# A change to a kernel

A Trainium2 kernel in Tile. Each change is traced through the code before it is run; then its result is given, and at the end why.

## The inputs

The reference program's inputs, by name, type and shape:

~~~text
L0_attn_x: float32 [4, 512, 256]
L0_attn_W_K: float32 [16, 128, 256]
L0_attn_W_Q: float32 [16, 128, 256]
L0_attn_W_V: float32 [16, 128, 256]
L0_attn_W_O: float32 [256, 2048]
L0_ffn_down_w: float32 [256, 128]
L0_ffn_down_b: float32 [128]
L0_ffn_up_w: float32 [128, 256]
L0_ffn_up_b: float32 [256]
L0_ffn_router_w: float32 [256, 8]
L0_ffn_router_b: float32 [8]
L0_ffn_shared_w1: float32 [128, 128]
L0_ffn_shared_b1: float32 [128]
L0_ffn_shared_w2: float32 [128, 128]
L0_ffn_shared_b2: float32 [128]
L0_ffn_core_w: float32 [256, 256]
L0_ffn_core_b: float32 [256]
L0_ffn_e0_w1: float32 [128, 128]
L0_ffn_e0_b1: float32 [128]
L0_ffn_e0_w2: float32 [128, 128]
L0_ffn_e0_b2: float32 [128]
L0_ffn_e1_w1: float32 [128, 256]
L0_ffn_e1_b1: float32 [256]
L0_ffn_e1_w2: float32 [256, 128]
L0_ffn_e1_b2: float32 [128]
L0_ffn_e2_w1: float32 [128, 384]
L0_ffn_e2_b1: float32 [384]
L0_ffn_e2_w2: float32 [384, 128]
L0_ffn_e2_b2: float32 [128]
L0_ffn_e3_w1: float32 [128, 512]
L0_ffn_e3_b1: float32 [512]
L0_ffn_e3_w2: float32 [512, 128]
L0_ffn_e3_b2: float32 [128]
L0_ffn_e4_w1: float32 [128, 128]
L0_ffn_e4_b1: float32 [128]
L0_ffn_e4_w2: float32 [128, 128]
L0_ffn_e4_b2: float32 [128]
L0_ffn_e5_w1: float32 [128, 256]
L0_ffn_e5_b1: float32 [256]
L0_ffn_e5_w2: float32 [256, 128]
L0_ffn_e5_b2: float32 [128]
L0_ffn_e6_w1: float32 [128, 384]
L0_ffn_e6_b1: float32 [384]
L0_ffn_e6_w2: float32 [384, 128]
L0_ffn_e6_b2: float32 [128]
L0_ffn_e7_w1: float32 [128, 512]
L0_ffn_e7_b1: float32 [512]
L0_ffn_e7_w2: float32 [512, 128]
L0_ffn_e7_b2: float32 [128]
L0_c: float32 [4, 256]
L0_wmod: float32 [256, 1536]
~~~

## The kernel

This version passes the check below. Parts that the changes do not touch are left out, as marked.

~~~python
from contextlib import ExitStack
import numpy as np
import concourse.bass as bass
import concourse.tile as tile
from concourse import mybir
from concourse.bass import ts
from concourse.masks import make_causal_mask, make_identity
# ... lines 8 to 13 stand in the diff
PSUM = bass.MemoryType.PSUM
P = 128
B, S, D = 4, 512, 256
H, DH = 16, 128
NT = S // P
DC = D // P
HG = 4
NG = H // HG
L = 128
HID = (128, 256, 384, 512, 128, 256, 384, 512)
E = len(HID)
# ... lines 25 to 30 stand in the diff
U_W1, U_W2, U_LAST, U_CORE, U_DOWN = 0, 5, 10, 11, 12
UP_AT = 2 * P
C_B1, C_B2, C_DOWN = 0, NCH + 1, NCH + 1 + E + 1
C_END = C_DOWN + 1
R_UP, R_CORE, R_ROUTER, R_COST, R_DESC = 0, D, 2 * D, 2 * D + E, 2 * D + 2 * E
R_END = R_DESC + E
E_AT = (256, 0, 384, 768)
E_STEP = 384
E_END = 1280
R = 32
NB = P // R
PAIR_AT = (0, 4, 7, 9)
PAIRS = 10
# ... lines 44 to 49 stand in the diff
    tc: tile.TileContext,
    x: bass.AP,
    wqk: bass.AP,
    wv: bass.AP,
    wo: bass.AP,
    wf: bass.AP,
    router: bass.AP,
    cols: bass.AP,
    rows: bass.AP,
    c_t: bass.AP,
    wmod: bass.AP,
    out: bass.AP,
):
    nc = tc.nc
    const = ctx.enter_context(tc.tile_pool(name="const", bufs=1))
    work = ctx.enter_context(tc.tile_pool(name="work", bufs=2))
    small = ctx.enter_context(tc.tile_pool(name="small", bufs=2))
    psum = ctx.enter_context(tc.tile_pool(name="psum", bufs=2, space=PSUM))
    dram = ctx.enter_context(tc.tile_pool(name="dram", bufs=1, space=bass.MemoryType.DRAM))
    def mm3(o, w, m, start: bool, stop: bool):
        (wh, wl), (mh, ml) = w, m
        nc.tensor.matmul(o, lhsT=wl, rhs=mh, start=start, stop=False)
        nc.tensor.matmul(o, lhsT=wh, rhs=ml, start=False, stop=False)
        nc.tensor.matmul(o, lhsT=wh, rhs=mh, start=False, stop=stop)
    def f32(a: bass.AP) -> bass.AP:
# ... lines 75 to 88 stand in the diff
    def load_x(b: int):
# ... lines 90 to 96 stand in the diff
        nc.sync.dma_start(st, src)
        if tag == "wu":
            u = const.tile([P, 2, 512], F32R, tag=tag, name=nm, bufs=10)
        else:
            u = work.tile([P, 2, 512], F32R, tag=tag, name=nm)
# ... lines 102 to 135 stand in the diff
    nc.vector.memset(mask[:, : NT - 1, :], 0.0)
    make_causal_mask(nc, mask[:, NT - 1, :], mask_val=MASKED)
    maskf = mask.rearrange("p t k -> p (t k)")
    def spread(k: int, n: int) -> bass.AP:
        return ident[:n, k : k + 1].to_broadcast([n, P])
    sc_e = small.tile([P, DC, B], F32, tag="silu_e", name="sc_e")
    nc.scalar.activation(sc_e, cT, AF.Exp, scale=-1.0)
    sc_d = small.tile([P, DC, B], F32, tag="silu_d", name="sc_d")
    nc.vector.tensor_scalar(sc_d, sc_e, 1.0, None, ALU.add)
    sc_r = small.tile([P, DC, B], F32, tag="silu_r", name="sc_r")
# ... lines 146 to 187 stand in the diff
            pg, lhsT=spread(b, B), rhs=gates[:, which, :], start=True, stop=True
        )
        t = const.tile([P, D], F32, tag=f"gate{b}", name=f"gate_{b}_{which}")
        nc.scalar.copy(t, pg)
        return t
    def normed(b: int, which: int):
        st = small.tile([P, NT, 6], F32, tag="st", name=f"st_{b}_{which}")
        mv = small.tile([P, NT, 2], F32, tag="mv", name=f"mv_{b}_{which}")
        for t in range(NT):
            nc.vector.bn_stats(st[:, t, :], xs[b][:, t, :])
# ... lines 198 to 212 stand in the diff
                xn[:, :, t, :],
                xs[b][:, t, :].rearrange("p (c d) -> p c d", c=DC),
                mv[:, t, 0:1],
                rstd[:, t : t + 1],
                ALU.subtract,
                ALU.mult,
            )
        return xn
    def modulated(b: int, which: int, xn):
        hF = xn.rearrange("p c t d -> p c (t d)")
        hi = const.tile([P, DC, S], F32R, tag=f"hTh{b}", name=f"hTh_{b}_{which}")
        lo = const.tile([P, DC, S], F32R, tag=f"hTl{b}", name=f"hTl_{b}_{which}")
        for c in range(DC):
# ... lines 226 to 297 stand in the diff
        tot = small.tile([P, NT], F32, tag="tot", name=f"tot_{b}_{h}", bufs=4)
        inv = small.tile([P, NT], F32, tag="inv", name=f"inv_{b}_{h}", bufs=4)
        for t in range(NT):
            n = (t + 1) * P
            ps = psum.tile([P, S], F32, tag="sc", name=f"ps_{b}_{h}_{t}")
            if t == 0:
                nc.tensor.matmul(ps[:, :n], lhsT=q[0], rhs=k[0], start=True, stop=True)
            else:
                at = ts(t - 1, P)
                mm3(ps[:, :n], (q[1][:, at], q[2][:, at]), (k[1][:, :n], k[2][:, :n]), True, True)
            et = e[:, E_AT[t] : E_AT[t] + n]
            nc.vector.tensor_tensor_reduce(
                out=et,
                in0=ps[:, :n],
                in1=maskf[:, S - n :],
                scale=-SCALE,
                scalar=BIG,
                op0=ALU.add,
                op1=ALU.min,
                accum_out=nm[:, t : t + 1],
            )
# ... lines 319 to 329 stand in the diff
        to = tb.rearrange("p i (n r) -> p n i r", r=R)
        nc.vector.transpose(to[:, 0], blocks[:, E_AT[0] // P])
        for c in range(NT):
            t = max(c, 1)
            n = NT - t
            first = PAIR_AT[c] + t - c
            at, step = E_AT[t] // P + c, E_STEP // P
            nc.vector.transpose(
                to[:, first : first + n], blocks[:, at : at + (n - 1) * step + 1 : step]
            )
        moved = dram.tile([NB, R, NB, X], F32, tag="moved", name=f"moved_{b}_{h}")
# ... lines 341 to 344 left out
        aT = work.tile([P, NB, X], F32, tag="aT", name=f"aT_{b}_{h}", bufs=3)
        nc.sync.dma_start(aT, moved.rearrange("i s a x -> (i s) a x"))
        return aT
    def parted(b: int, h: int, aT):
        hi = work.tile([P, NB, X_LAST], F32R, tag="aTh", name=f"aTh_{b}_{h}")
        full = aT[:, :, :X_LAST]
        nc.scalar.copy(hi, full)
        lo = full.bitcast(F32R)
        rest(nc.gpsimd, lo, full, hi)
        return hi, lo, aT[:, :, X_LAST:]
    def mixed(b: int, h: int, aT):
        hi, lo, last = aT
        vh, vl, vf = vs[b, h // 2]
        d = ts(h % 2, DH)
        pz = psum.tile([P, NB, NT, R], F32, tag="av", name=f"pz_{b}_{h}", bufs=1)
        for c in range(NT - 1):
            s = slice(PAIR_AT[c] * R, PAIR_AT[c + 1] * R)
            mm3(pz[:, :, c:, :], (vh[:, c, d], vl[:, c, d]), (hi[:, :, s], lo[:, :, s]), c == 0, False)
        nc.tensor.matmul(pz[:, :, NT - 1, :], lhsT=vf[:, d], rhs=last, start=False, stop=True)
        zh = work.tile([P, S], F32R, tag="zh", name=f"zh_{b}_{h}", bufs=3)
        zl = work.tile([P, S], F32R, tag="zl", name=f"zl_{b}_{h}", bufs=3)
        by_block = "p (t a r) -> p a t r"
        nc.scalar.copy(zh.rearrange(by_block, a=NB, r=R), pz)
        rest(
            nc.vector,
            zl.rearrange(by_block, a=NB, r=R),
            pz,
            zh.rearrange(by_block, a=NB, r=R),
        )
        return zh, zl
    def pair(a: bass.AP) -> bass.AP:
        return a.unsqueeze(1).to_broadcast([P, 2, a.shape[-1]])
    outs: dict[tuple[int, int], list] = {}
    def project_out(b: int, h: int, z):
        g, j = h // HG, h % HG
        if j == 0:
            outs[b, g] = [
                psum.tile([P, 2, D], F32, tag=f"po{u}", name=f"po_{b}_{g}_{u}", bufs=1)
                for u in range(NT // 2)
            ]
        for u, po in enumerate(outs[b, g]):
            for t in range(2):
                tok = ts(2 * u + t, P)
                mm3(
                    po[:, t, :],
                    (z[0][:, tok], z[1][:, tok]),
                    part(wo_u[h // 2], (h % 2) * D, D),
                    j == 0 and t == 0,
                    j == HG - 1 and t == 1,
                )
            if j == HG - 1:
                tmp = work.tile([P, 2, D], F32, tag="tmp", name=f"tmp_{b}_{g}_{u}")
                nc.vector.tensor_tensor(tmp, po, pair(gate_a[b]), ALU.mult)
                xu = xs[b][:, 2 * u : 2 * u + 2, :]
                nc.gpsimd.tensor_tensor(xu, xu, tmp, ALU.add)
    def each(a: bass.AP) -> bass.AP:
# ... lines 401 to 423 stand in the diff
        nc.scalar.activation(lg, lg, AF.Exp)
        nc.vector.tensor_reduce(sm, lg, AX.X, ALU.add)
        nc.vector.reciprocal(sm, sm)
        nc.vector.tensor_tensor(lg, lg, each(sm), ALU.mult)
        def top(nm):
            m, s, first, hot = t2("m" + nm), t3("s" + nm), t2("f" + nm), t3("h" + nm)
            nc.vector.tensor_reduce(m, lg, AX.X, ALU.max)
            nc.vector.tensor_tensor(s, lg, each(m), ALU.is_equal)
            nc.vector.tensor_tensor(s, s, row(R_DESC), ALU.mult)
            nc.vector.tensor_reduce(first, s, AX.X, ALU.max)
            nc.vector.tensor_tensor(hot, s, each(first), ALU.is_equal)
# ... lines 435 to 440 left out
        nc.scalar.activation(g2, g2, AF.Exp)
        nc.vector.tensor_scalar(g1, g2, 1.0, None, ALU.add)
        nc.vector.reciprocal(g1, g1)
        nc.vector.tensor_mul(g2, g2, g1)
        nc.vector.tensor_tensor(hot1, hot1, each(g1), ALU.mult)
        nc.vector.tensor_tensor(hot2, hot2, each(g2), ALU.mult)
        nc.vector.tensor_tensor(hot1, hot1, hot2, ALU.add)
        gt = small.tile([P, NT, 2, E], F32, tag="r_gt", name=f"r_gt_{b}", bufs=B)
        hi = gt[:, :, 0, :].bitcast(F32R)
        nc.vector.tensor_copy(hi, hot1)
        rest(nc.vector, gt[:, :, 1, :], hot1, hi)
        return gt
# ... lines 453 to 462 stand in the diff
    ]
# ... lines 464 to 492 stand in the diff
            else:
                start_batch(b + 1)
        if b == 0 and h < HG:
            if h + 2 < HG:
                wqk_u[h + 2] = load_unit(wqk[h + 2], f"wqk{h + 2}")
            if h == 0:
# ... lines 499 to 506 stand in the diff
        waiting.append((b, h, turned(b, h, e)))
        if b == B - 1 and h + HG < H:
            wqk_u[h + HG] = load_unit(wqk[h + HG], f"wqk{h + HG}")
            if h % 2 == 0:
                wv_u[(h + HG) // 2] = load_unit(wv[(h + HG) // 2], f"wv{(h + HG) // 2}")
        if b == 0 and h >= HG and h % 2 == 0:
# ... lines 513 to 534 stand in the diff
        )
    def w2(i: int):
# ... lines 537 to 626 stand in the diff
                    rhs=gT,
                    start=True,
                    stop=True,
                )
                spreads[e] = work.tile([P, S], F32, tag="tmp", name=f"spread_{b}_{e}")
# ... lines 632 to 684 stand in the diff
    a = {k.removeprefix("L0_"): np.asarray(v) for k, v in inputs.items()}
    def chunked(w):
        return w.reshape(-1, P, w.shape[1]).transpose(1, 0, 2).reshape(P, -1)
    def heads(w):
        return w.reshape(H, DH, DC, P).transpose(0, 3, 2, 1)
    q, k, v = (heads(a[f"attn_W_{n}"]) for n in "QKV")
    firsts = [a[f"ffn_e{e}_w1"] for e in range(E)] + [a["ffn_shared_w1"]]
    seconds = [a[f"ffn_e{e}_w2"] for e in range(E)] + [a["ffn_shared_w2"]]
    b1s = [a[f"ffn_e{e}_b1"] for e in range(E)] + [a["ffn_shared_b1"]]
    b2s = [a[f"ffn_e{e}_b2"] for e in range(E)] + [a["ffn_shared_b2"]]
    w1 = np.concatenate(firsts, axis=1)
    w2 = np.concatenate([chunked(w) for w in seconds], axis=1)
# ... lines 697 to 734 left out
    arrays, args = {}, []
    for name, v in packed.items():
        v = np.ascontiguousarray(v)
        arrays[f"in_{name}"] = v
        args.append(
            nc.dram_tensor(
# ... lines 741 to 748 left out
~~~

## The check

Each version is built for the chip and then run in the instruction-level simulator with its race detector on. The run must end, and the outputs must be finite and agree with the reference within bounds. A version can fail by a data race, a semaphore race, a deadlock, NaN or inf, wrong values, a read of memory that it has not written, or a refusal by the build. The simulator fills memory that was never written with NaN and refuses most reads of bytes that still belong to an earlier tile. Tile gives a tile its slot at its first write; tiles of one tag take their slots in the order in which the code first writes them, while other ready work may be reordered; a deadlock over slots is found when the kernel is built. The race detector takes semaphore waits and drains, with what follows from them, as order. Queue order serves between TensorE's matmuls and transposes, except in the row-tile case below; on another engine it does not order a compute instruction's write after an earlier compute instruction's read, whatever the distance. It also counts as data races, when nothing orders them, two engines on one PSUM bank and 32-partition quadrant, reads included; two matmuls from different row tiles of one tiling mode into one bank and quadrant; and two Pool instructions in which different Q7 cores both read or both write the same 16 partitions, the cores being counted from each operand's start partition. A wait on an engine's compute instruction covers its earlier compute instructions. Most reads of SBUF or PSUM bytes last written under another tensor's name are refused, padding included.

## Change 1, to the kernel above

~~~diff
--- before.py
+++ after.py
@@ -8,6 +8,7 @@
 from concourse._compat import with_exitstack
 F32 = mybir.dt.float32
 F32R = mybir.dt.float32r
+I32 = mybir.dt.int32
 AF = mybir.ActivationFunctionType
 ALU = mybir.AluOpType
 AX = mybir.AxisListType
@@ -25,6 +26,7 @@
 NCH = sum(HID) // P
 COST_LAMBDA = 1e-07
 LN_EPS = 1e-05
+RSQRT_BITS = float(0x5F3759DF)
 SCALE = 1.0 / DH**0.5
 MASKED = -1e10
 BIG = 3e38
@@ -44,6 +46,14 @@
 X = PAIRS * R
 X_LAST = PAIR_AT[NT - 1] * R
 LAG = 3
+LATE_UNITS = (
+    (3, "wu", 0),
+    (9, "e", 1),
+    (U_LAST, "e", 1),
+    (U_CORE, "T", 2),
+    (8, "wu", 4),
+    (4, "wu", 4),
+)
 @with_exitstack
 def adaln_attention_moe_kernel(
     ctx: ExitStack,
@@ -75,14 +85,9 @@
         return a.bitcast(F32)
     def rest(eng, lo, full, hi):
         eng.tensor_tensor(lo, full, f32(hi), ALU.subtract)
+    ctx.enter_context(tc.manual_schedule(engines={mybir.EngineType.PE}))
     cT = const.tile([P, DC, B], F32, tag="cT", name="cT")
     nc.sync.dma_start(cT, c_t.rearrange("(c p) b -> p c b", p=P))
-    wm = {}
-    for n in range(3):
-        for c in range(DC):
-            tag = ("zh", "zl")[c]
-            wm[n, c] = work.tile([P, 512], F32, tag=tag, name=f"wmod_{n}_{c}", bufs=3)
-            nc.sync.dma_start(wm[n, c], wmod[ts(c, P), ts(n, 512)])
     xs = []
     for b in range(B):
         xs.append(const.tile([P, NT, D], F32, tag=f"x{b}", name=f"x{b}"))
@@ -90,7 +95,13 @@
         nc.sync.dma_start(
             xs[b], x[b * S : (b + 1) * S, :].rearrange("(t p) d -> p t d", p=P)
         )
-    def load_unit(src: bass.AP, nm: str, early: bool = False, tag: str = "wu"):
+    wm = {}
+    def load_wm(n: int):
+        for c in range(DC):
+            tag = ("zh", "zl")[c]
+            wm[n, c] = work.tile([P, 512], F32, tag=tag, name=f"wmod_{n}_{c}", bufs=3)
+            nc.sync.dma_start(wm[n, c], wmod[ts(c, P), ts(n, 512)])
+    def load_unit(src: bass.AP, nm: str, early: bool = False, tag: str = "wu", seen=None):
         st = work.tile([P, 512], F32, tag="stage", name=f"st_{nm}")
         n = src.shape[-1]
         st = st[:, :n]
@@ -102,34 +113,65 @@
         hi, lo = u[:, 0, :n], u[:, 1, :n]
         if early:
             nc.scalar.copy(hi, st)
-            rest(nc.vector, lo, st, hi)
         else:
             nc.gpsimd.tensor_scalar(hi, st, 1.0, 1.0, ALU.mult, ALU.mult)
-            rest(nc.gpsimd, lo, st, hi)
+        rest(nc.gpsimd, lo, st, hi)
+        if seen:
+            seen(st)
         return hi, lo
     def part(u, at: int, n: int):
         return u[0][:, at : at + n], u[1][:, at : at + n]
+    later: dict[int, list] = {}
     wqk_u: dict[int, tuple] = {}
     wv_u: dict[int, tuple] = {}
     wo_u: dict[int, tuple] = {}
     wf_u: dict[int, tuple] = {}
-    def load_wf(u: int, tag: str = "wu"):
+    gb1 = const.tile([P, NCH], F32, tag="gb1", name="gb1")
+    cpart = const.tile([P, NCH], F32, tag="cpart", name="cpart")
+    def constant_part(u: int, st: bass.AP):
+        i = (u - U_W2) * 4
+        pc = psum.tile([P, 4], F32, tag="pj", name=f"pc_{u}", bufs=3)
+        for k in range(4):
+            nc.tensor.matmul(
+                pc[:, k : k + 1],
+                lhsT=st[:, ts(k, P)],
+                rhs=gb1[:, i + k : i + k + 1],
+                start=True,
+                stop=True,
+            )
+        nc.vector.tensor_copy(cpart[:, i : i + 4], pc)
+    def load_wf(u: int, tag: str = "wu", at: int | None = None):
+        def constant(st):
+            if at is None:
+                constant_part(u, st)
+            else:
+                later.setdefault(at, []).append((constant_part, u, st))
         wf_u[u] = load_unit(
-            wf[:, u * 512 : min((u + 1) * 512, wf.shape[1])], f"wf{u}", tag=tag
+            wf[:, u * 512 : min((u + 1) * 512, wf.shape[1])],
+            f"wf{u}",
+            tag=tag,
+            seen=constant if U_W2 <= u < U_LAST else None,
         )
+    ct = const.tile([P, C_END], F32, tag="cols", name="cols")
+    nc.gpsimd.dma_start(ct, cols)
+    b1 = ct[:, C_B1:C_B2]
+    nc.scalar.activation(gb1, b1[:, :NCH], AF.Gelu)
     load_x(0)
+    load_wm(0)
     wv_u[0] = load_unit(wv[0], "wv0", True)
     wqk_u[0] = load_unit(wqk[0], "wqk0", True)
+    load_wm(1)
+    load_wm(2)
     wqk_u[1] = load_unit(wqk[1], "wqk1", True)
     for b in range(1, B):
         load_x(b)
-    ct = const.tile([P, C_END], F32, tag="cols", name="cols")
-    nc.gpsimd.dma_start(ct, cols)
     rt = const.tile([P, R_END], F32, tag="rows", name="rows")
     nc.gpsimd.dma_start(rt, rows.partition_broadcast(P))
     router_w = const.tile([P, DC, E], F32, tag="router", name="router")
     nc.gpsimd.dma_start(router_w, router.rearrange("p (c n) -> p c n", n=E))
-    b1 = ct[:, C_B1:C_B2]
+    rw = const.tile([P, DC, 2, E], F32R, tag="rw", name="rw")
+    nc.vector.tensor_copy(rw[:, :, 0, :], router_w)
+    rest(nc.vector, rw[:, :, 1, :], router_w, rw[:, :, 0, :])
     ident = const.tile([P, P], F32, tag="ident", name="ident")
     make_identity(nc, ident)
     mask = const.tile([P, NT, P], F32, tag="mask", name="mask")
@@ -146,42 +188,43 @@
     nc.vector.reciprocal(sc_r, sc_d)
     sc = small.tile([P, DC, B], F32, tag="silu", name="sc")
     nc.vector.tensor_mul(sc, cT, sc_r)
-    modr = []
-    for n in range(3):
-        pm = psum.tile([P, 512], F32, tag="pj", name=f"pm_{n}", bufs=3)
-        for c in range(DC):
-            nc.tensor.matmul(
-                pm[:B, :],
-                lhsT=sc[:, c, :],
-                rhs=wm[n, c],
-                start=(c == 0),
-                stop=(c == DC - 1),
-            )
-        modr.append(work.tile([B, 512], F32, tag="kl" if n else "kh", name=f"modr_{n}"))
-        nc.vector.tensor_copy(modr[n], pm[:B, :])
-    def mod_cols(f: int, n: int) -> bass.AP:
-        return modr[f // 512][:, f % 512 : f % 512 + n]
-    pt = psum.tile([P, 8, B], F32, tag="pj", name="pt_mod", bufs=3)
-    firsts = [0, P, D, D + P, 3 * D, 3 * D + P, 4 * D, 4 * D + P]
-    for i, f in enumerate(firsts):
-        nc.tensor.transpose(pt[:, i, :], mod_cols(f, P), ident[:B, :B])
+    def mod_w(c: int, f: int, n: int) -> bass.AP:
+        return wm[f // 512, c][:, f % 512 : f % 512 + n]
     modT = const.tile([P, 8, B], F32, tag="modT", name="modT")
-    for i in (0, 4):
-        nc.vector.tensor_copy(modT[:, i : i + 2, :], pt[:, i : i + 2, :])
-        nc.vector.tensor_scalar(
-            modT[:, i + 2 : i + 4, :], pt[:, i + 2 : i + 4, :], 1.0, None, ALU.add
-        )
+    def modulation(which: int):
+        pt = psum.tile([P, 4, B], F32, tag="pj", name=f"pt_mod_{which}", bufs=3)
+        for i in range(4):
+            for c in range(DC):
+                nc.tensor.matmul(
+                    pt[:, i, :],
+                    lhsT=mod_w(c, 3 * D * which + i * P, P),
+                    rhs=sc[:, c, :],
+                    start=(c == 0),
+                    stop=(c == DC - 1),
+                )
+        m = modT[:, 4 * which : 4 * which + 4, :]
+        nc.vector.tensor_copy(m[:, :2, :], pt[:, :2, :])
+        nc.vector.tensor_scalar(m[:, 2:, :], pt[:, 2:, :], 1.0, None, ALU.add)
     gates = const.tile([B, 2, D], F32, tag="gates", name="gates")
-    for i, f in enumerate((2 * D, 5 * D)):
-        g = mod_cols(f, D)
-        sgn = work.tile([B, D], F32, tag="tmp", name=f"g_sgn_{i}")
+    def make_gates():
+        pm = psum.tile([B, 2, D], F32, tag="pj", name="pm", bufs=3)
+        for i in range(2):
+            for c in range(DC):
+                nc.tensor.matmul(
+                    pm[:, i, :],
+                    lhsT=sc[:, c, :],
+                    rhs=mod_w(c, (3 * i + 2) * D, D),
+                    start=(c == 0),
+                    stop=(c == DC - 1),
+                )
+        g = work.tile([B, 2, D], F32, tag="kh", name="g_raw")
+        nc.scalar.copy(g, pm)
+        sgn = work.tile([B, 2, D], F32, tag="kl", name="g_sgn")
         nc.vector.tensor_scalar(sgn, g, 0.0, 2.0, ALU.is_ge, ALU.mult)
-        mag = work.tile([B, D], F32, tag="tmp", name=f"g_mag_{i}")
+        mag = work.tile([B, 2, D], F32, tag="tmp", name="g_mag")
         nc.vector.tensor_scalar(mag, g, -1.0, None, ALU.mult)
         nc.vector.scalar_tensor_tensor(mag, mag, 0.25, g, op0=ALU.max, op1=ALU.max)
-        nc.vector.scalar_tensor_tensor(
-            gates[:, i, :], sgn, 1.0, mag, op0=ALU.subtract, op1=ALU.mult
-        )
+        nc.vector.scalar_tensor_tensor(gates, sgn, 1.0, mag, op0=ALU.subtract, op1=ALU.mult)
     def gate_rows(b: int, which: int):
         pg = psum.tile([P, D], F32, tag="pj", name=f"pg_{b}_{which}", bufs=3)
         nc.tensor.matmul(
@@ -198,15 +241,18 @@
             nc.vector.bn_aggr(mv[:, t, :], st[:, t, :])
         ve = small.tile([P, NT], F32, tag="ve", name=f"ve_{b}_{which}")
         nc.vector.tensor_scalar(ve, mv[:, :, 1], LN_EPS, None, ALU.add)
-        r0 = small.tile([P, NT], F32, tag="r0", name=f"r0_{b}_{which}")
-        nc.scalar.activation(r0, ve, AF.Ln)
-        nc.scalar.activation(r0, r0, AF.Exp, scale=-0.5)
-        nt = small.tile([P, NT], F32, tag="nt", name=f"nt_{b}_{which}")
-        nc.vector.tensor_mul(nt, r0, r0)
-        nc.vector.tensor_mul(nt, nt, ve)
-        nc.vector.tensor_scalar(nt, nt, -0.5, 1.5, ALU.mult, ALU.add)
-        rstd = small.tile([P, NT], F32, tag="rstd", name=f"rstd_{b}_{which}")
-        nc.vector.tensor_mul(rstd, r0, nt)
+        half = small.tile([P, NT], I32, tag="half", name=f"half_{b}_{which}")
+        nc.vector.tensor_scalar(half, ve.bitcast(I32), 1, None, ALU.logical_shift_right)
+        bits = small.tile([P, NT], I32, tag="bits", name=f"bits_{b}_{which}")
+        nc.vector.tensor_scalar(bits, half, -1.0, RSQRT_BITS, ALU.mult, ALU.add)
+        rstd = bits.bitcast(F32)
+        for i in range(3):
+            nt = small.tile([P, NT], F32, tag="nt", name=f"nt_{b}_{which}_{i}")
+            nc.vector.tensor_mul(nt, rstd, rstd)
+            nc.vector.scalar_tensor_tensor(nt, nt, -0.5, ve, op0=ALU.mult, op1=ALU.mult)
+            to = small.tile([P, NT], F32, tag="rstd", name=f"rstd_{b}_{which}_{i}")
+            nc.vector.scalar_tensor_tensor(to, nt, 1.5, rstd, op0=ALU.add, op1=ALU.mult)
+            rstd = to
         xn = work.tile([P, DC, NT, P], F32, tag="xn", name=f"xn_{b}_{which}", bufs=1)
         for t in range(NT):
             nc.vector.tensor_scalar(
@@ -226,72 +272,71 @@
             ptr = psum.tile([P, S], F32, tag="pj", name=f"ptn_{b}_{which}_{c}", bufs=3)
             for t in range(NT):
                 nc.tensor.transpose(ptr[:, ts(t, P)], xn[:, c, t, :], ident)
-            nc.vector.tensor_scalar(
-                hF[:, c, :],
-                ptr,
-                modT[:, 4 * which + 2 + c, b : b + 1],
-                modT[:, 4 * which + c, b : b + 1],
-                ALU.mult,
-                ALU.add,
-            )
+            scale = modT[:, 4 * which + 2 + c, b : b + 1]
+            shift = modT[:, 4 * which + c, b : b + 1]
+            if c:
+                nc.scalar.activation(hF[:, c, :], ptr, AF.Identity, bias=shift, scale=scale)
+            else:
+                nc.vector.tensor_scalar(hF[:, c, :], ptr, scale, shift, ALU.mult, ALU.add)
             nc.scalar.copy(hi[:, c, :], hF[:, c, :])
             rest(nc.vector, lo[:, c, :], hF[:, c, :], hi[:, c, :])
-        return hF, hi, lo
+        return hi, lo
     hT: dict[int, tuple] = {}
     gate_a: dict[int, bass.AP] = {}
     vs: dict[tuple[int, int], tuple] = {}
     xns: dict[tuple[int, int], bass.AP] = {}
     def norm_batch(b: int, which: int):
         xns[b, which] = normed(b, which)
+    def gate_attention(b: int):
+        gate_a[b] = gate_rows(b, 0)
     def start_batch(b: int):
-        hT[b] = modulated(b, 0, xns[b, 0])[1:]
-        gate_a[b] = gate_rows(b, 0)
-    def values(b: int, pr: int):
+        hT[b] = modulated(b, 0, xns[b, 0])
+    def values(b: int, pr: int, u: int):
         hh, hl = hT[b]
-        vh = work.tile([P, NT - 1, 2 * DH], F32R, tag="vh", name=f"vh_{b}_{pr}", bufs=3)
-        vl = work.tile([P, NT - 1, 2 * DH], F32R, tag="vl", name=f"vl_{b}_{pr}", bufs=3)
-        vf = work.tile([P, 2 * DH], F32, tag="vf", name=f"vf_{b}_{pr}", bufs=3)
-        for u in range(NT // 2):
-            pv = psum.tile([P, 2, 2 * DH], F32, tag="pj", name=f"pv_{b}_{pr}_{u}", bufs=3)
-            for t in range(2):
-                tok = ts(2 * u + t, P)
-                for c in range(DC):
-                    mm3(
-                        pv[:, t, :],
-                        (hh[:, c, tok], hl[:, c, tok]),
-                        part(wv_u[pr], c * 2 * DH, 2 * DH),
-                        c == 0,
-                        c == DC - 1,
-                    )
-            n = 2 if u == 0 else 1
-            s = slice(2 * u, 2 * u + n)
-            nc.scalar.copy(vh[:, s, :], pv[:, :n, :])
-            rest(nc.vector, vl[:, s, :], pv[:, :n, :], vh[:, s, :])
-            if u:
-                nc.scalar.copy(vf, pv[:, 1, :])
-        vs[b, pr] = vh, vl, vf
-    def project(b: int, h: int):
-        hh, hl = hT[b]
-        got = []
-        for w, nm in enumerate("qk"):
-            pp = psum.tile([P, S], F32, tag="pj", name=f"p{nm}_{b}_{h}", bufs=3)
+        if u == 0:
+            vs[b, pr] = (
+                work.tile([P, NT - 1, 2 * DH], F32R, tag="vh", name=f"vh_{b}_{pr}", bufs=3),
+                work.tile([P, NT - 1, 2 * DH], F32R, tag="vl", name=f"vl_{b}_{pr}", bufs=3),
+                work.tile([P, 2 * DH], F32, tag="vf", name=f"vf_{b}_{pr}", bufs=3),
+            )
+        vh, vl, vf = vs[b, pr]
+        pv = psum.tile([P, 2, 2 * DH], F32, tag="pj", name=f"pv_{b}_{pr}_{u}", bufs=3)
+        for t in range(2):
+            tok = ts(2 * u + t, P)
             for c in range(DC):
                 mm3(
-                    pp,
-                    part(wqk_u[h], (DC * w + c) * DH, DH),
-                    (hh[:, c, :], hl[:, c, :]),
+                    pv[:, t, :],
+                    (hh[:, c, tok], hl[:, c, tok]),
+                    part(wv_u[pr], c * 2 * DH, 2 * DH),
                     c == 0,
                     c == DC - 1,
                 )
-            f = 0 if w else P
-            first = work.tile([P, P], F32, tag=f"{nm}f", name=f"{nm}f_{b}_{h}")
-            hi = work.tile([P, S - f], F32R, tag=f"{nm}h", name=f"{nm}h_{b}_{h}")
-            lo = work.tile([P, S - f], F32R, tag=f"{nm}l", name=f"{nm}l_{b}_{h}")
-            nc.scalar.copy(first, pp[:, :P])
-            nc.scalar.copy(hi, pp[:, f:])
-            rest(nc.vector, lo, pp[:, f:], hi)
-            got.append((first, hi, lo))
-        return got
+        n = 2 if u == 0 else 1
+        s = slice(2 * u, 2 * u + n)
+        nc.scalar.copy(vh[:, s, :], pv[:, :n, :])
+        rest(nc.vector, vl[:, s, :], pv[:, :n, :], vh[:, s, :])
+        if u:
+            nc.scalar.copy(vf, pv[:, 1, :])
+    def project(b: int, h: int, w: int):
+        hh, hl = hT[b]
+        nm = "qk"[w]
+        pp = psum.tile([P, S], F32, tag="pj", name=f"p{nm}_{b}_{h}", bufs=3)
+        for c in range(DC):
+            mm3(
+                pp,
+                part(wqk_u[h], (DC * w + c) * DH, DH),
+                (hh[:, c, :], hl[:, c, :]),
+                c == 0,
+                c == DC - 1,
+            )
+        f = 0 if w else P
+        first = work.tile([P, P], F32, tag=f"{nm}f", name=f"{nm}f_{b}_{h}")
+        hi = work.tile([P, S - f], F32R, tag=f"{nm}h", name=f"{nm}h_{b}_{h}")
+        lo = work.tile([P, S - f], F32R, tag=f"{nm}l", name=f"{nm}l_{b}_{h}")
+        nc.scalar.copy(first, pp[:, :P])
+        nc.scalar.copy(hi, pp[:, f:])
+        rest(nc.vector, lo, pp[:, f:], hi)
+        return first, hi, lo
     def weights(b: int, h: int, q, k):
         e = work.tile([P, E_END], F32, tag="e", name=f"e_{b}_{h}")
         nm = small.tile([P, NT], F32, tag="nmax", name=f"nmax_{b}_{h}", bufs=4)
@@ -319,11 +364,10 @@
             nc.scalar.activation(
                 et, et, AF.Exp, bias=nm[:, t : t + 1], scale=-1.0, accum_out=tot[:, t : t + 1]
             )
-        nc.vector.reciprocal(inv, tot)
-        for t in range(NT):
-            et = e[:, E_AT[t] : E_AT[t] + (t + 1) * P]
-            nc.gpsimd.tensor_scalar(et, et, inv[:, t : t + 1], 1.0, ALU.mult, ALU.mult)
-        return e
+            one = slice(t, t + 1)
+            nc.vector.reciprocal(inv[:, one], tot[:, one])
+            nc.gpsimd.tensor_scalar(et, et, inv[:, one], 1.0, ALU.mult, ALU.mult)
+            yield e
     def turned(b: int, h: int, e):
         tb = work.tile([P, NB, X], F32, tag="T", name=f"T_{b}_{h}")
         blocks = e.rearrange("p (n i s) -> p n i s", i=NB, s=R)
@@ -401,23 +445,25 @@
         return a.unsqueeze(2).to_broadcast([P, NT, E])
     def row(at: int) -> bass.AP:
         return rt[:, at : at + E].unsqueeze(1).to_broadcast([P, NT, E])
-    def route(b: int, hF):
+    def route(b: int, h):
         def t3(nm):
             return small.tile([P, NT, E], F32, tag=f"r_{nm}", name=f"r_{nm}_{b}", bufs=1)
         def t2(nm):
             return small.tile([P, NT], F32, tag=f"r_{nm}", name=f"r_{nm}_{b}", bufs=1)
-        pl = psum.tile([P, NT, E], F32, tag="pj", name=f"pl_{b}", bufs=3)
+        pl = psum.tile([P, NT, 2, E], F32, tag="pj", name=f"pl_{b}", bufs=3)
+        parts = [(c, a) for c in range(DC) for a in h]
         for t in range(NT):
-            for c in range(DC):
+            for i, (c, a) in enumerate(parts):
                 nc.tensor.matmul(
-                    pl[:, t, :],
-                    lhsT=hF[:, c, ts(t, P)],
-                    rhs=router_w[:, c, :],
-                    start=(c == 0),
-                    stop=(c == DC - 1),
+                    pl[:, t].rearrange("p k e -> p (k e)"),
+                    lhsT=a[:, c, ts(t, P)],
+                    rhs=rw[:, c].rearrange("p k e -> p (k e)"),
+                    start=(i == 0),
+                    stop=(i == len(parts) - 1),
                 )
         lg, mx, sm = t3("lg"), t2("mx"), t2("sm")
-        nc.vector.tensor_tensor(lg, pl, row(R_ROUTER), ALU.add)
+        nc.vector.tensor_reduce(lg, pl.rearrange("p t k e -> p t e k"), AX.X, ALU.add)
+        nc.vector.tensor_tensor(lg, lg, row(R_ROUTER), ALU.add)
         nc.vector.tensor_tensor(lg, lg, row(R_COST), ALU.subtract)
         nc.vector.tensor_reduce(mx, lg, AX.X, ALU.max)
         nc.vector.tensor_tensor(lg, lg, each(mx), ALU.subtract)
@@ -453,10 +499,11 @@
     h2T: dict[int, tuple] = {}
     routed: dict[int, bass.AP] = {}
     def before_ffn(b: int):
-        hF, hi, lo = modulated(b, 1, xns[b, 1])
-        h2T[b] = hi, lo
-        routed[b] = route(b, hF)
+        h2T[b] = modulated(b, 1, xns[b, 1])
+    def choose(b: int):
+        routed[b] = route(b, h2T[b])
     norm_batch(0, 0)
+    modulation(0)
     start_batch(0)
     order = [
         (b, h) for g in range(NG) for b in range(B) for h in range(g * HG, (g + 1) * HG)
@@ -464,29 +511,27 @@
     N = len(order)
     waiting = []
     done = []
-    def project_next(n: int):
-        b, h = order[n]
-        if h % 2 == 0:
-            values(b, h // 2)
-        return project(b, h)
-    later: dict[int, list] = {}
     def finish(n: int, b: int, h: int, z):
         project_out(b, h, z)
         if h == H - 1:
             later.setdefault(n + 1, []).append((norm_batch, b, 1))
-            later.setdefault(n + 2, []).append((before_ffn, b))
+            later.setdefault(n + 3, []).append((before_ffn, b))
+            later.setdefault(n + 4, []).append((choose, b))
     def part_one(k: int):
         b, h, aT = waiting[k]
         waiting[k] = b, h, parted(b, h, aT)
-    qk = project_next(0)
+    b, h = order[0]
+    values(b, h // 2, 0)
+    q, k = project(b, h, 0), project(b, h, 1)
+    later[1] = [(make_gates,)]
+    for b in range(B):
+        later[2 + b] = [(gate_attention, b)]
+    later[2 + B] = [(modulation, 1)]
     for n, (b, h) in enumerate(order):
-        e = weights(b, h, *qk)
-        for f, *args in later.pop(n, ()):
-            f(*args)
-        if len(waiting) > 1:
-            part_one(-2)
-        if done:
-            finish(n, *done.pop())
+        scores = weights(b, h, q, k)
+        nb, nh = order[n + 1] if n + 1 < N else (None, None)
+        next(scores)
+        next(scores)
         if n < B * HG and n % HG < 2 and b + 1 < B:
             if n % HG == 0:
                 norm_batch(b + 1, 0)
@@ -499,8 +544,22 @@
                 wv_u[1] = load_unit(wv[1], "wv1")
             if h in (1, 2):
                 wo_u[h - 1] = load_unit(wo[h - 1], f"wo{h - 1}")
-        if n + 1 < N:
-            qk = project_next(n + 1)
+        if nb is not None:
+            q = project(nb, nh, 0)
+        next(scores)
+        if nb is not None:
+            k = project(nb, nh, 1)
+        e = next(scores)
+        for f, *args in later.pop(n, ()):
+            f(*args)
+        if len(waiting) > 1:
+            part_one(-2)
+        if h % 2 == 0:
+            values(b, h // 2, 1)
+        elif nb is not None:
+            values(nb, nh // 2, 0)
+        if done:
+            finish(n, *done.pop())
         if len(waiting) == LAG:
             db, dh, aT = waiting.pop(0)
             done.append((db, dh, mixed(db, dh, aT)))
@@ -513,22 +572,8 @@
             u = h // 2
             wo_u[u] = load_unit(wo[u], f"wo{u}")
         if b == B - 1 and h + HG >= H:
-            for u in ((U_DOWN, 0), (5,), (1, 6), (2,))[h + HG - H]:
-                load_wf(u)
-    for k in range(-2, 0):
-        part_one(k)
-    for n, w in enumerate(waiting, N):
-        for f, *args in later.pop(n, ()):
-            f(*args)
-        finish(n, *done.pop())
-        done.append((*w[:2], mixed(*w)))
-    n = N + len(waiting)
-    finish(n, *done.pop())
-    for k in sorted(later):
-        for f, *args in later[k]:
-            f(*args)
-    for u, tag in ((7, "wu"), (3, "wu"), (8, "wu"), (4, "wu"), (9, "e"), (U_LAST, "e"), (U_CORE, "T")):
-        load_wf(u, tag)
+            for u in ((U_DOWN, 0), (1, 5), (6,), (2, 7))[h + HG - H]:
+                load_wf(u, at=n + 1)
     def w1(i: int):
         return part(wf_u[U_W1 + i // 4], (i % 4) * P, P) if i < NCH else part(
             wf_u[U_LAST], 0, P
@@ -537,90 +582,132 @@
         return part(wf_u[U_W2 + i // 4], (i % 4) * P, P) if i < NCH else part(
             wf_u[U_LAST], P, P
         )
-    gb1 = const.tile([P, NCH], F32, tag="gb1", name="gb1")
-    nc.scalar.activation(gb1, b1[:, :NCH], AF.Gelu)
-    gb1s = const.tile([P, NCH, 2], F32R, tag="gb1s", name="gb1s")
-    nc.vector.tensor_copy(gb1s[:, :, 0], gb1)
-    rest(nc.vector, gb1s[:, :, 1], gb1, gb1s[:, :, 0])
     chunks = [(e, c) for e, n in enumerate(HID) for c in range(n // P)]
-    pc = psum.tile([P, E, 2], F32, tag="pj", name="pc", bufs=3)
-    for i, (e, c) in enumerate(chunks):
-        for k, w in enumerate(w2(i)):
-            nc.tensor.matmul(
-                pc[:, e, :],
-                lhsT=w,
-                rhs=gb1s[:, i, :],
-                start=(c == 0 and k == 0),
-                stop=(c == HID[e] // P - 1 and k == 1),
-            )
     cexp = const.tile([P, E], F32, tag="cexp", name="cexp")
-    nc.vector.tensor_reduce(cexp, pc, AX.X, ALU.add)
-    csum = small.tile([P, 2], F32, tag="csum", name="csum")
-    nc.vector.tensor_reduce(csum[:, 0:1], cexp, AX.X, ALU.add)
-    nc.vector.tensor_reduce(csum[:, 1:2], ct[:, C_B2 : C_B2 + E], AX.X, ALU.add)
     cvec = const.tile([P, 1], F32, tag="cvec", name="cvec")
-    nc.vector.tensor_tensor(cvec, csum[:, 0:1], csum[:, 1:2], ALU.add)
-    nc.vector.scalar_tensor_tensor(
-        cvec, ct[:, C_B2 + E : C_B2 + E + 1], 0.1, cvec, op0=ALU.mult, op1=ALU.add
-    )
+    def constant_of(e: int):
+        i = chunks.index((e, 0))
+        nc.vector.tensor_reduce(
+            cexp[:, e : e + 1], cpart[:, i : i + HID[e] // P], AX.X, ALU.add
+        )
+    def constant_of_all():
+        csum = small.tile([P, 2], F32, tag="csum", name="csum", bufs=1)
+        nc.vector.tensor_reduce(csum[:, 0:1], cexp, AX.X, ALU.add)
+        nc.vector.tensor_reduce(csum[:, 1:2], ct[:, C_B2 : C_B2 + E], AX.X, ALU.add)
+        nc.vector.tensor_tensor(cvec, csum[:, 0:1], csum[:, 1:2], ALU.add)
+        nc.vector.scalar_tensor_tensor(
+            cvec, ct[:, C_B2 + E : C_B2 + E + 1], 0.1, cvec, op0=ALU.mult, op1=ALU.add
+        )
     both = const.tile([2 * E, E], F32R, tag="both", name="both")
     nc.vector.tensor_tensor(both, ident[: 2 * E, :E], ident[: 2 * E, E : 2 * E], ALU.add)
     obias = rt[:, R_UP:R_CORE]
     nc.vector.tensor_tensor(obias, rt[:, R_UP:R_CORE], rt[:, R_CORE:R_ROUTER], ALU.add)
-    def ffn(b: int):
+    def before_chunks(b: int):
         hh, hl = h2T[b]
         pd = psum.tile([P, S], F32, tag="pj", name=f"pd_{b}", bufs=3)
         for c in range(DC):
             mm3(pd, part(wf_u[U_DOWN], c * L, L), (hh[:, c, :], hl[:, c, :]), c == 0, c == DC - 1)
-        gf = work.tile([P, S], F32, tag="stage", name=f"gf_{b}")
+        gf = work.tile([P, S], F32, tag="aTh", name=f"gf_{b}")
         nc.scalar.activation(gf, pd, AF.Gelu, bias=ct[:, C_DOWN : C_DOWN + 1])
         ghh = work.tile([P, S], F32R, tag="vh", name=f"ghh_{b}", bufs=3)
         ghl = work.tile([P, S], F32R, tag="vl", name=f"ghl_{b}", bufs=3)
         nc.vector.tensor_copy(ghh, gf)
         rest(nc.vector, ghl, gf, ghh)
-        hF = work.tile([P, DC, S], F32, tag="T", name=f"h2F_{b}")
-        gxh = work.tile([P, DC, S], F32R, tag="aTh", name=f"gxh_{b}")
-        gxl = work.tile([P, DC, S], F32R, tag="aT", name=f"gxl_{b}", bufs=3)
-        for c in range(DC):
-            nc.gpsimd.tensor_tensor(hF[:, c, :], f32(hh[:, c, :]), f32(hl[:, c, :]), ALU.add)
-            nc.scalar.activation(hF[:, c, :], hF[:, c, :], AF.Gelu)
-            nc.gpsimd.tensor_scalar(gxh[:, c, :], hF[:, c, :], 1.0, 1.0, ALU.mult, ALU.mult)
-            rest(nc.gpsimd, gxl[:, c, :], hF[:, c, :], gxh[:, c, :])
         pgt = psum.tile([2 * E, NT, P], F32, tag="pj", name=f"pgt_{b}", bufs=3)
         for t in range(NT):
             nc.tensor.transpose(
                 pgt[:, t, :], routed[b][:, t].rearrange("p k e -> p (k e)"), ident
             )
-        gT = work.tile([2 * E, S], F32R, tag="kh", name=f"gT_{b}")
+        gT = work.tile([2 * E, S], F32R, tag="stage", name=f"gT_{b}")
         nc.vector.tensor_copy(gT, pgt.rearrange("e t p -> e (t p)"))
+        return ghh, ghl, gT
+    prepared: dict[int, tuple] = {}
+    def ffn(b: int):
+        hh, hl = h2T[b]
+        if b == 0:
+            prepared[b] = before_chunks(b)
+        ghh, ghl, gT = prepared[b]
         oacc = work.tile([P, S], F32, tag="kh", name=f"oacc_{b}")
         waiting = []
         accs = {}
+        spreads = {}
+        shared = (NCH, E, 0, 1)
+        order = [(i, e, c, HID[e] // P) for i, (e, c) in enumerate(chunks)]
+        order = [shared, *order] if b else [*order, shared]
+        last = order[-1][1]
+        oh = work.tile([P, S], F32R, tag="kh", name=f"oh_{b}")
+        ol = work.tile([P, S], F32R, tag="kl", name=f"ol_{b}")
         def second(i, e, c, n, act):
             if c == 0:
-                accs[e] = psum.tile([P, S], F32, tag=f"po{e % 2}", name=f"acc_{b}_{e}", bufs=1)
-            mm3(accs[e], w2(i), act, c == 0, c == n - 1)
+                accs[e] = psum.tile(
+                    [P, S],
+                    F32,
+                    tag=f"po{e % 2}" if b else "pj",
+                    name=f"acc_{b}_{e}",
+                    bufs=1 if b else 3,
+                )
+            acc = accs[e]
+            mm3(acc, w2(i), act, c == 0, c == n - 1)
             if c < n - 1:
                 return
+            if b == 0 and e < E:
+                constant_of(e)
+            if e == last:
+                oF = work.tile([P, S], F32, tag="kl", name=f"oF_{b}")
+                pieces = 2 if b == B - 1 else 1
+                for k in range(pieces):
+                    s = slice(k * S // pieces, (k + 1) * S // pieces)
+                    if e == E:
+                        nc.vector.scalar_tensor_tensor(
+                            oF[:, s], acc[:, s], 0.1, oacc[:, s], op0=ALU.mult, op1=ALU.add
+                        )
+                    else:
+                        nc.vector.scalar_tensor_tensor(
+                            oF[:, s],
+                            acc[:, s],
+                            cexp[:, e : e + 1],
+                            spreads[e][:, s],
+                            op0=ALU.subtract,
+                            op1=ALU.mult,
+                        )
+                        nc.vector.tensor_tensor(oF[:, s], oF[:, s], oacc[:, s], ALU.add)
+                    nc.vector.tensor_copy(oh[:, s], oF[:, s])
+                    rest(nc.vector, ol[:, s], oF[:, s], oh[:, s])
+                return
             if e == E:
-                nc.vector.scalar_tensor_tensor(
-                    oacc, accs[e], 0.1, oacc, op0=ALU.mult, op1=ALU.add
-                )
+                nc.vector.tensor_scalar(oacc, acc, 0.1, cvec, ALU.mult, ALU.add)
                 return
             to = oacc
-            if e:
+            if e or b:
                 to = work.tile([P, S], F32, tag="kl", name=f"part_{b}_{e}")
             nc.vector.scalar_tensor_tensor(
-                to, accs[e], cexp[:, e : e + 1], spreads[e], op0=ALU.subtract, op1=ALU.mult
-            )
-            if e:
+                to, acc, cexp[:, e : e + 1], spreads[e], op0=ALU.subtract, op1=ALU.mult
+            )
+            if e or b:
                 nc.gpsimd.tensor_tensor(oacc, oacc, to, ALU.add)
-        spreads = {}
-        for i in range(NCH + 1):
-            e, c = chunks[i] if i < NCH else (E, 0)
-            n = HID[e] // P if i < NCH else 1
+            if b == 0 and e == E - 1:
+                constant_of_all()
+                nc.gpsimd.tensor_scalar(oacc, oacc, cvec, 1.0, ALU.add, ALU.mult)
+        gxh = work.tile([P, DC, S], F32R, tag="aT", name=f"gxh_{b}", bufs=3)
+        gxl = work.tile([P, DC, S], F32R, tag="aT", name=f"gxl_{b}", bufs=3)
+        def rest_of_inputs():
+            hF = work.tile([P, DC, S], F32, tag="T", name=f"h2F_{b}")
+            for c in range(DC):
+                nc.gpsimd.tensor_tensor(hF[:, c, :], f32(hh[:, c, :]), f32(hl[:, c, :]), ALU.add)
+                nc.scalar.activation(hF[:, c, :], hF[:, c, :], AF.Gelu)
+                nc.gpsimd.tensor_scalar(gxh[:, c, :], hF[:, c, :], 1.0, 1.0, ALU.mult, ALU.mult)
+                rest(nc.gpsimd, gxl[:, c, :], hF[:, c, :], gxh[:, c, :])
+        def gate_outputs():
+            gate_b = gate_rows(b, 1)
+            gbias = work.tile([P, D], F32, tag="vf", name=f"gbias_{b}", bufs=3)
+            nc.gpsimd.tensor_tensor(gbias, obias, gate_b, ALU.mult)
+            for u in range(NT // 2):
+                xu = xs[b][:, 2 * u : 2 * u + 2, :]
+                nc.gpsimd.tensor_tensor(xu, xu, pair(gbias), ALU.add)
+            return gate_b
+        for k, (i, e, c, n) in enumerate(order):
             if e < E and c == 0:
-                psp = psum.tile([P, S], F32, tag="av", name=f"psp_{b}_{e}", bufs=1)
+                psp = psum.tile([P, S], F32, tag="pj", name=f"psp_{b}_{e}", bufs=3)
                 nc.tensor.matmul(
                     psp,
                     lhsT=both[:, e : e + 1].to_broadcast([2 * E, P]),
@@ -632,53 +719,96 @@
                 nc.scalar.copy(spreads[e], psp)
             ph = psum.tile([P, S], F32, tag="sc", name=f"ph_{b}_{i}")
             mm3(ph, w1(i), (ghh, ghl), True, True)
-            if len(waiting) == 2:
-                second(*waiting.pop(0))
-            hid = work.tile([P, S], F32, tag="stage", name=f"hid_{b}_{i}")
+            hid = work.tile(
+                [P, S], F32, tag="xn" if b and k % 3 == 2 else "aTh", name=f"hid_{b}_{i}",
+                bufs=1 if b and k % 3 == 2 else 2,
+            )
             nc.scalar.activation(hid, ph, AF.Gelu, bias=b1[:, i : i + 1])
-            ah = work.tile([P, S], F32R, tag="zh", name=f"ah_{b}_{i}", bufs=3)
-            al = work.tile([P, S], F32R, tag="zl", name=f"al_{b}_{i}", bufs=3)
+            at = "v" if k % 4 == 3 else "z"
+            ah = work.tile([P, S], F32R, tag=f"{at}h", name=f"ah_{b}_{i}", bufs=3)
+            al = work.tile([P, S], F32R, tag=f"{at}l", name=f"al_{b}_{i}", bufs=3)
             nc.vector.tensor_copy(ah, hid)
             rest(nc.vector, al, hid, ah)
+            if len(waiting) == 3:
+                second(*waiting.pop(0))
             waiting.append((i, e, c, n, (ah, al)))
-        for w in waiting:
-            second(*w)
-        oF = work.tile([P, S], F32, tag="kl", name=f"oF_{b}")
-        nc.scalar.activation(oF, oacc, AF.Identity, bias=cvec)
-        oh = work.tile([P, S], F32R, tag="zh", name=f"oh_{b}", bufs=3)
-        ol = work.tile([P, S], F32R, tag="zl", name=f"ol_{b}", bufs=3)
-        nc.vector.tensor_copy(oh, oF)
-        rest(nc.vector, ol, oF, oh)
-        gate_b = gate_rows(b, 1)
+            if k == 8:
+                rest_of_inputs()
+            if k == 14:
+                gate_b = gate_outputs()
+            if k == 16 and b + 1 < B:
+                prepared[b + 1] = before_chunks(b + 1)
+            yield
+        second(*waiting.pop(0))
+        pys = []
         for u in range(NT // 2):
-            py = psum.tile([P, 2, D], F32, tag="pj", name=f"py_{b}_{u}", bufs=3)
+            pys.append(psum.tile([P, 2, D], F32, tag="pj", name=f"py_{b}_{u}", bufs=3))
             for t in range(2):
                 tok = ts(2 * u + t, P)
                 for c in range(DC):
                     mm3(
-                        py[:, t, :],
+                        pys[u][:, t, :],
                         (gxh[:, c, tok], gxl[:, c, tok]),
                         part(wf_u[U_CORE], c * D, D),
-                        c == 0,
+                        c == 0 and t == 0,
                         False,
                     )
+            second(*waiting.pop(0))
+        yield
+        for u, py in enumerate(pys):
+            y = work.tile([P, 2, D], F32, tag="tmp", name=f"y_{b}_{u}")
+            xu = xs[b][:, 2 * u : 2 * u + 2, :]
+            r0 = b * S + 2 * u * P
+            for t in range(2):
+                tok = ts(2 * u + t, P)
                 mm3(
-                    py[:, t, :],
-                    (oh[:, tok], ol[:, tok]),
-                    part(wf_u[U_LAST], UP_AT, D),
-                    False,
-                    True,
+                    py[:, t, :], (oh[:, tok], ol[:, tok]), part(wf_u[U_LAST], UP_AT, D), False, t == 1
                 )
-            y = work.tile([P, 2, D], F32, tag="tmp", name=f"y_{b}_{u}")
-            nc.vector.tensor_tensor(y, py, pair(obias), ALU.add)
-            nc.vector.tensor_tensor(y, y, pair(gate_b), ALU.mult)
-            nc.gpsimd.tensor_tensor(y, y, xs[b][:, 2 * u : 2 * u + 2, :], ALU.add)
-            r0 = b * S + 2 * u * P
-            nc.sync.dma_start(
-                out[r0 : r0 + 2 * P, :].rearrange("(t p) d -> p t d", p=P), y
-            )
-    for b in range(B):
-        ffn(b)
+            if b < B - 1:
+                nc.vector.tensor_tensor(y, py, pair(gate_b), ALU.mult)
+                nc.gpsimd.tensor_tensor(y, y, xu, ALU.add)
+                nc.sync.dma_start(
+                    out[r0 : r0 + 2 * P, :].rearrange("(t p) d -> p t d", p=P), y
+                )
+            else:
+                for t in range(2):
+                    nc.vector.tensor_tensor(y[:, t, :], py[:, t, :], gate_b, ALU.mult)
+                    nc.vector.tensor_tensor(y[:, t, :], y[:, t, :], xu[:, t, :], ALU.add)
+                    nc.sync.dma_start(out[r0 + t * P : r0 + (t + 1) * P, :], y[:, t, :])
+        yield
+    def all_ffn():
+        before = None
+        for b in range(B):
+            f = ffn(b)
+            for i in range(NCH + 2):
+                next(f)
+                yield
+                if i == 3 and before:
+                    next(before)
+                    yield
+            before = f
+        next(before)
+        yield
+    part_one(-2)
+    steps = all_ffn()
+    n = N
+    for _ in steps:
+        for f, *args in later.pop(n, ()):
+            f(*args)
+        if done:
+            finish(n, *done.pop())
+        if waiting:
+            db, dh, aT = waiting.pop(0)
+            done.append((db, dh, mixed(db, dh, aT)))
+        if n == N:
+            part_one(-1)
+        for u, tag, at in LATE_UNITS:
+            if at == n - N:
+                load_wf(u, tag, n + 1)
+        next(steps, None)
+        if n > N + LAG:
+            next(steps, None)
+        n += 1
 def kernel(**inputs):
     import concourse.bacc as _bacc
     from concourse.bass_utils import run_bass_kernel_spmd as _run
~~~

### Trace

1. Hunks in order.
   - Constants: I32, RSQRT_BITS, LATE_UNITS (unit, tag, step).
   - Setup: `tc.manual_schedule(engines={mybir.EngineType.PE})`. wm loads move behind `load_wm` (tags zh/zl, bufs=3).
   - `load_unit`: gains `seen`; the `lo` part goes to gpsimd.
   - `constant_part`: PSUM tag pj, writes cpart. gb1, ct and rw move up or are new.
   - `modulation` and `make_gates`: replace modr (pj, tags kh, kl, tmp).
   - `normed`: bit-trick rsqrt in small tiles half, bits, nt, rstd.
   - `modulated`: one half goes to ScalarE.
   - `values` and `project`: split by u and by w.
   - `weights`: becomes a generator, four yields.
   - `route`: pl is [P, NT, 2, E], 256 bytes per expert set of four tokens.
   - Main loop: new order, later[1] to later[6], wf loads with `at=n + 1`.
   - FFN: becomes `before_chunks` plus generators. gf moves from stage to aTh, gT to stage, hid to aTh or xn, accs to pj for b=0, psp from av to pj, gxh to aT.
   - Tail: drained attention heads are interleaved with `steps`.

2. PSUM space. Tags sc (2), av (1), po0 (1), po1 (1), pj (3) make 8 banks, the chip's count. pm is [4, 2, 256] fp32, 2048 bytes, one bank. Do the two groups in pm or the four in pt spoil each other? The second `start` clears bits over the bank, not data, by the Trainium skill's page on PSUM, and each earlier group has ended. That closes.

3. py: `c == 0 and t == 0` starts the bank. t=1's first matmul finds cleared bits and overwrites, in columns of its own. Only the last mm3 with oh ends it, later. No other group starts in that bank between, since the tile is live.

4. wm slots. modulation(0) reads wm[0]. make_gates (n=1) reads f=512 and 1280, so wm[1], wm[2]. modulation(1) at n=6 reads 768 to 1279, again wm[1] and wm[2]. mixed first writes zh at n=3. Is one slot of three enough until n=6? zh_0 takes wm_0's. At n=4, `finish` reads zh_0 before `mixed` in PE order, so zh_1 can reuse that slot. Slots come from a free pool, so this closes.

5. rsqrt: half is a logical shift of int32 bits, legal. `half * -1 + RSQRT_BITS` goes through fp32, so the guess is rounded by some tens of units, harmless to a seed. Each round computes rstd·(1.5 − 0.5·ve·rstd²), the right iteration, three times. Values close.

6. wu slots (10). At n=60 live: wqk12 to 15, wv6, wv7, wo6, wo7. Seven wf units go in during n=60 to 63 as the projections finish; wf3 at n=64 is the tenth. wf8 and wf4 at n=68 take wo6 and wo7, last read by finish at n=65 and n=67. That closes.

7. Constants. Unit 5 is loaded at n=61, its part runs at 62; unit 6 at 63; unit 7 at 64; unit 9 at 66; unit 8 at 69. `constant_of(5)` needs chunks 11 and 12 (units 7 and 8) and runs in second(12), at k=15, n=70. Every cpart column is written earlier in the code. gb1 is written from ct after its load.

8. tmp slots in the FFN. Spreads 0 and 1 fill both; spreads 2's copy at k=3 waits for second(0), which PE issues in that same k without needing the copy. Closes. For b=1, y_0_0 waits for second(0) at k=4; PE reaches it with psp2 in the third pj slot. Closes too.

9. aTh slots at the tail. The tag has the pool's default of two: `hi = work.tile([P, NB, X_LAST], F32R, tag="aTh", ...)`. At iteration n, waiting is [n−3, n−2, n−1]; `part_one(-2)` writes aTh for n−2, then mixed pops n−3. At n=63 this parts head 61 and mixes head 60. After the append, waiting is [61, 62, 63]. Before the tail, `part_one(-2)` parts 62. It takes the slot of 60, whose reader mixed(60) was issued at n=63. So both slots now hold 61 and 62, neither mixed.

10. What is written next under aTh? `for _ in steps:` advances the generator before its body runs. That first advance enters ffn(0): `prepared[b] = before_chunks(b)`, where `gf = work.tile([P, S], F32, tag="aTh", ...)` is written by ScalarE's Gelu. gf_0 is the third aTh tile, after 61 and 62 in first-write order. It needs the release of 61, whose reader is mixed(61): `(hi[:, :, s], lo[:, :, s])` on PE.

11. Where does mixed(61) stand in PE order? It is in the loop body at n=64: `db, dh, aT = waiting.pop(0)` then mixed, after the first advance returns. That advance goes on past gf to the first yield, so it has already emitted, for k=0, `mm3(ph, w1(i), (ghh, ghl), True, True)`. ghh comes from `nc.vector.tensor_copy(ghh, gf)`.

12. Can something break the circle? gf_0 waits for mixed(61); ph_0 waits for ghh_0, thus gf_0; mixed(61) stands behind ph_0 on PE. Reordering PE would break it, but the change puts PE under `manual_schedule`, taken here as the code's order; its definition is not printed. Could gf take another slot? The tag has only two, and 62 is read later still, by mixed at n=65. Could gf be first written before 62? Code order within a tag forbids it. The old kernel had gf under stage and drained the waiting heads before the FFN. The circle stays closed.

13. Remaining tail, briefly. stage: st_wf7 waits for its constant at n=64, and gT_0 can take the other slot. vh: ghh_0 takes the slot freed by mixed of (2, 15) at n=62. h2T[0] and routed[0] are set at n=58 and n=59, before use. None is worse.

14. Weighing: the arithmetic, pj, tmp, wu and constants all hold. The aTh cycle at the first FFN step holds on every schedule in which PE keeps the code's order, and a slot deadlock is found at build time, before any run. The forecast is a deadlock among gf_0, ph_0 and mixed of head 61; doubt remains only over how strictly the manual schedule binds PE.

Verdict before the run: it deadlocks (chance of passing: 16 in 100).

### Result

The version deadlocked.

~~~text
DeadlockException: Deadlock detected!
Tile gf_0_8546 (needed by I-8547, InstActivation from kernel.py::611) is waiting for a slot of tag 'aTh' of pool 'work' (bufs=2); all of that tag's slots are held by aTh_3_13_8472, aTh_3_14_8536.
Tile st_wf3_8652 (needed by I-8653, InstDMACopy from kernel.py::108) is waiting for a slot of tag 'stage' of pool 'work' (bufs=2); all of that tag's slots are held by gT_0_8557, st_wf7_8526.
If the tiles on a line above must be live at the same time, raise bufs= for their tag or give some of them another tag.
  line 875, in kernel: with tile.TileContext(nc, schedule_with_timeline_sim=True) as tc:
~~~

## Trying a fix

Steps 9 to 12 found this fault. The message's gf_0_8546 is step 10's tile, and aTh_3_13_8472 and aTh_3_14_8536 are heads 61 and 62, holding both aTh slots. The st_wf3_8652 line follows from it: st_wf7_8526 waits for its constant part behind ph_0, while gT_0_8557 is still to be read.

~~~diff
--- before.py
+++ after.py
@@ -608,5 +608,5 @@
         for c in range(DC):
             mm3(pd, part(wf_u[U_DOWN], c * L, L), (hh[:, c, :], hl[:, c, :]), c == 0, c == DC - 1)
-        gf = work.tile([P, S], F32, tag="aTh", name=f"gf_{b}")
+        gf = work.tile([P, S], F32, tag="xn", name=f"gf_{b}", bufs=1)
         nc.scalar.activation(gf, pd, AF.Gelu, bias=ct[:, C_DOWN : C_DOWN + 1])
         ghh = work.tile([P, S], F32R, tag="vh", name=f"ghh_{b}", bufs=3)
~~~

The xn slot is free for gf_0: xn_1_1 is last read at n=62 and xn_2_1 comes at n=64. It adds no space, and gf is released by two vector instructions. gf_1 follows xn_3_1, whose transposes run at n=70. hid_0_0 still waits under aTh for mixed of head 61, but PE reaches that after ph_0 without needing hid_0_0. The risk is another circle among aTh, zh, tmp and pj, or a race hidden so far. Chance of passing: 77 in 100.

The patched version passed the check.

The run confirms that moving `gf` to `xn` opens the circle: the build ends, and no fault shows behind it. `gT` stayed under `stage` and `hid` under `aTh`, so both waits clear once `gf_0` has a slot. The patch cures the fault and keeps the interleaved tail; it gives up only a choice of two slots, since `gf` shares one with `normed` and some `hid` tiles. The patched version was not run on a chip.

## Why change 1 failed

A tile whose tag is full waits for the last access, here the last reader, of an older tile. If an engine held to code order must first pass an instruction that needs the new tile, no order exists; the check's slot rule and the message decide this, with `manual_schedule` read as code order. Before the change `gf` stood under `stage`, and the waiting heads were mixed before the first `ffn` call, so in the code no reader of an old `aTh` tile stood behind the FFN, and PE was not yet under `manual_schedule`.

On a chip. The build stops while the instructions are being ordered, so no program exists and nothing reaches a chip.

The trace in hindsight. The forecast was right, and steps 9 to 12 decided it. One small false count is in step 6, "At n=60 live: wqk12 to 15": `project` for head 60 ran at n=59, so `wqk12` was already read out. The tenth-slot count still holds: `wo6`, `wo7`, seven units and `wf3`. Step 12 rested on the unprinted definition of `manual_schedule`; the results fit its reading that PE keeps the code's order. Step 13 saw `st_wf7` holding `stage` until n=64, and that wait cleared in the patched version without moving `gT` off `stage`.

To carry over. When a change interleaves a new phase with an old pipeline on an engine held to code order, find for each reused tag whether the new phase's write has a free slot and, if not, which old tile must give one up. Then check that this tile's last reader can run without that engine first passing an instruction that depends on the write. Old tiles whose slots the write does not need may stay unread.
